# A change to a kernel

A Trainium2 kernel in raw Bass. Each change is traced through the code before it is run; then its result is given, and at the end why.

## The inputs

The reference program's inputs, by name, type and shape:

~~~text
x: float32 [16, 512, 128]
adj: float32 [512, 512]
L0_gnn_Wg0: float32 [128, 128]
L0_gnn_bg0: float32 [128]
L0_gnn_Wg1: float32 [128, 128]
L0_gnn_bg1: float32 [128]
L0_gnn_Wih: float32 [4, 512, 128]
L0_gnn_Whh: float32 [4, 512, 128]
L0_gnn_bih: float32 [4, 512]
L0_gnn_bhh: float32 [4, 512]
L1_gnn_alpha_train: float32 [512]
L1_gnn_w: float32 [128, 128]
L1_gnn_d: float32 [128]
L1_gnn_fc_in_w: float32 [128, 128]
L1_gnn_fc_in_b: float32 [128]
L2_gnn_W1: float32 [128, 128]
L2_gnn_b1: float32 [128]
L2_gnn_W2: float32 [128, 128]
L2_gnn_b2: float32 [128]
L3_gnn_W_lin: float32 [128, 128]
L3_gnn_W_val: float32 [128, 128]
L3_gnn_a: float32 [4, 32]
L3_gnn_W_out: float32 [128, 128]
L3_gnn_src: int32 [256]
L3_gnn_dst: int32 [256]
~~~

## The kernel

This version passes the check below. Parts that the changes do not touch are left out, as marked.

~~~python
from contextlib import ExitStack
import concourse.bass as bass
from concourse import mybir
F32 = mybir.dt.float32
I32 = mybir.dt.int32
ALU = mybir.AluOpType
ACT = mybir.ActivationFunctionType
AX = mybir.AxisListType
ds = bass.ds
P = 128
N = 512
C = N // P
B = 16
D = 128
TINY = 1e-30
HOUSE = N - 2
class Link:
    def __init__(self, eng, sem, lag=0):
        self.eng, self.sem, self.lag, self.n = eng, sem, lag, 0
    def __call__(self, ins):
        self.n += 1
        ins.then_inc(self.sem, 1)
        if self.n > self.lag:
            self.eng.wait_ge(self.sem, self.n - self.lag)
    def start(self, ins):
        self.n += 1
        ins.then_inc(self.sem, 1)
    def wait(self, back=0):
        self.eng.wait_ge(self.sem, self.n - back)
    def flush(self):
        self.eng.wait_ge(self.sem, self.n)
    def now(self, ins):
        self.n += 1
        ins.then_inc(self.sem, 1)
        self.flush()
    def restart(self):
        self.eng.sem_clear(self.sem)
        self.n = 0
def magnitude(dve, out, x):
    return dve.scalar_tensor_tensor(out=out, in0=x, scalar=-1.0, in1=x, op0=ALU.mult, op1=ALU.max)
def take(eng, sem, n=1):
    eng.wait_ge(sem, n)
    eng.sem_inc(sem, -n)
def allocators(nc, ctx):
    def sb(name, shape, dt=F32):
        return ctx.enter_context(nc.sbuf_tensor(name, shape, dt))
    def ps(name, shape, dt=F32):
        return ctx.enter_context(nc.psum_tensor(name, shape, dt))
    def sem(name):
        return ctx.enter_context(nc.semaphore(name))
    return sb, ps, sem
def laplacian(nc, k, adj, x, ins):
    with ExitStack() as ctx:
# ... lines 54 to 70 left out
        def _(sp):
# ... lines 72 to 74 left out
            def get(to, name, view):
                sp.dma_start(to, view(ins[name])).then_inc(k.weights_loaded, 16)
# ... lines 77 to 90 left out
            for i, name in enumerate(("L0_gnn_bg0", "L0_gnn_bg1", "L2_gnn_b2")):
                get(k.rows[:, i, :], name, lambda w: w.rearrange("(o r) -> o r", o=1))
            get(k.alpha[:], "L1_gnn_alpha_train", lambda w: w.rearrange("(o n) -> o n", o=1).broadcast_to([P, N]))
            for i, name in enumerate(("L3_gnn_src", "L3_gnn_dst")):
                get(k.edge_row[:, i, :], name, lambda w: w.rearrange("(o e) -> o e", o=1).broadcast_to([P, E]))
        @block.gpsimd
        def _(pool):
            link = Link(pool, pool_link)
            link(pool.memset(k.ones[:], 1.0))
            pool.affine_select(out=k.ident[:], in_=k.ones[:], compare_op=ALU.is_equal, fill=0.0, base=0,
                               pattern=[[-1, P]], channel_multiplier=1).then_inc(consts, 1)
            pool.iota(k.iota[:], pattern=[[1, N]], base=0, channel_multiplier=0,
                      allow_small_or_imprecise_dtypes=True).then_inc(consts, 1)
            pool.iota(k.node[:], pattern=[[P, C]], base=0, channel_multiplier=1,
                      allow_small_or_imprecise_dtypes=True).then_inc(consts, 1)
# ... lines 106 to 121 left out
        def _(act):
            act.wait_ge(deg_ready, 1)
            act.activation(sums[:, 5, :], sums[:, 4, :], ACT.Sqrt).then_inc(root_ready, 1)
        @block.vector
        def _(dve):
# ... lines 127 to 139 left out
            link(dve.tensor_tensor(deg, rows, cols, ALU.add))
            link(dve.tensor_tensor(deg, deg, diag, ALU.subtract))
            link(dve.tensor_scalar(good, deg, 0.0, None, ALU.is_gt))
            link(dve.tensor_tensor(deg, deg, good, ALU.mult))
            link(dve.tensor_tensor(deg, deg, good, ALU.subtract))
            dve.tensor_scalar(deg, deg, 1.0, None, ALU.add).then_inc(deg_ready, 1)
            dve.wait_ge(root_ready, 1)
            link(dve.reciprocal(inv, root))
            link(dve.tensor_tensor(inv, inv, deg, ALU.mult))
            link(dve.tensor_tensor(root, root, inv, ALU.add))
            link(dve.tensor_scalar(root, root, 0.5, None, ALU.mult))
            link(dve.reciprocal(inv, root))
            link(dve.tensor_tensor(inv, inv, good, ALU.mult))
            for c in range(C):
# ... lines 154 to 165 left out
NB = 32
DELTA = 2.0 ** -50
def tridiagonal(nc, k):
    with ExitStack() as ctx:
        sb, ps, sem = allocators(nc, ctx)
        BF16 = mybir.dt.bfloat16
        PARTS = 3
        A = sb("A", [P, C, N])
# ... lines 174 to 176 left out
        first = sb("first", [P, C, N])
        vwv = sb("vwv", [P, C, NB + 3, 4])
        x_parts = sb("x_parts", [P, C, PARTS], BF16)
        x_rest = sb("x_rest", [P, C])
        prod = sb("prod_x", [P, C, 2 * NB])
        xx = sb("xx", [P, 2, C])
        on_pairs = sb("x_on_pairs", [P, C, 2 * NB])
        on_pairs_sum = sb("x_on_pairs_sum", [P, 2 * NB + 4])
        ae_terms = sb("ae_terms", [P, C, 5])
        xx_sum = sb("xx_sum", [P, 2])
        prod_e = sb("prod_e", [P, C, 2 * NB + 1])
        corr_ae = sb("corr_ae", [P, 2, C])
        v_y_ae = sb("v_y_ae", [P, 2, C, PARTS + 1])
# ... lines 190 to 195 left out
        pp_sum = sb("pp_sum", [P, 2])
        sc = sb("sc", [P, 8])
        root = sb("root", [P, 1])
        tiny = sb("tiny", [P, 1])
        off_panel = sb("off_panel", [P, NB])
        tau_panel = sb("tau_panel", [P, NB])
        vw_t = sb("vw_t", [P, N])
        wv_t = sb("wv_t", [P, N])
        change = ps("change", [P, C, N])
        row_e = ps("row_e", [P, 2 * NB])
        coef = ps("coef", [P, 2 * NB + 4])
        product = ps("product", [P, C, PARTS])
        totals = ps("totals", [P, 4])
        set_up = sem("set_up")
        dve_did = sem("tri_dve_did")
        opened = sem("panel_opened")
        norm_ready = sem("norm_ready2")
        coef_ready = sem("coef_ready")
        row_ready = sem("row_ready2")
        product_ready = sem("product_ready")
        dot_ready = sem("dot_ready")
        root_ready = sem("root_ready2")
        e_ready = sem("e_ready")
        column_ready = sem("column_ready")
        vt_ready = sem("vt_ready")
        half_ready = sem("half_ready")
        turned_ready = sem("turned_ready")
        sides_ready = sem("sides_ready")
        change_ready = sem("change_ready")
        cast_ready = sem("cast_ready")
        panel_kept = sem("panel_kept")
        pool_link = sem("tri_pool_link")
        scaled_ready = sem("x_scaled_ready")
        side_ready = sem("side_ready")
        x0_ready = sem("x0_ready")
        parts_ready = sem("x_parts_ready")
        newest_ready = sem("newest_ready")
        block = ctx.enter_context(nc.Block())
        q, q2, sgn, inv_nb, tau, k2 = (sc[:, i:i + 1] for i in range(6))
        v1, v2 = totals[:, 0:1], totals[:, 1:2]
        panels = [(p, p * NB, min(NB, HOUSE - p * NB), p * NB // P) for p in range(N // NB)]
        pos = {}
        def window(c, start, steps):
            return vwv[:, c].rearrange("p j t -> p (j t)")[:, 8 + start:8 + start + 4 * steps]
        def norm_of(n):
            return totals[:, 2:4] if n >= 3 else change[:, 0, 0:2]
        @block.vector
        def _(dve):
            did = [0]
            def mark(ins, *name):
                did[0] += 1
                ins.then_inc(dve_did, 1)
                pos[name] = did[0]
            def after(*name):
                dve.wait_ge(dve_did, pos[name])
            def after_all():
                dve.wait_ge(dve_did, did[0])
            dve.wait_ge(set_up, 5)
            mark(dve.memset(vwv[:], 0.0), "clear")
            mark(dve.memset(v_y_ae[:], 0.0), "clear")
            mark(dve.tensor_scalar(A[:], k.neg[:], -1.0, None, ALU.mult), "A")
            after("clear")
            mark(dve.tensor_copy(vwv[:, :, 0, 2], first[:, :, 0]), "e", 0)
            after("A")
            mark(dve.tensor_tensor(y_scaled[:], A[:, :, 0], below[:, :, 0], ALU.mult), "x masked")
            after("x masked")
            mark(dve.scalar_tensor_tensor(out=vwv[:, :, 0, 1], in0=vwv[:, :, 0, 2], scalar=DELTA, in1=y_scaled[:],
                                          op0=ALU.mult, op1=ALU.add), "x", 0)
            mark(dve.scalar_tensor_tensor(out=x_parts[:, :, 0], in0=vwv[:, :, 0, 2], scalar=DELTA, in1=y_scaled[:],
                                          op0=ALU.mult, op1=ALU.add), "x0")
            after("x0")
            mark(dve.tensor_tensor(xx[:], vwv[:, :, 0, 1:3].rearrange("p c t -> p t c"),
                                   vwv[:, :, 0, 1].unsqueeze(1).broadcast_to([P, 2, C]), ALU.mult), "xx")
            mark(dve.tensor_tensor(x_rest[:], vwv[:, :, 0, 1], x_parts[:, :, 0], ALU.subtract), "x_rest")
            mark(dve.tensor_tensor(x_parts[:, :, 1], vwv[:, :, 0, 1], x_parts[:, :, 0], ALU.subtract), "x1")
            after("x1")
            mark(dve.tensor_tensor(x_parts[:, :, 2], x_rest[:], x_parts[:, :, 1], ALU.subtract), "x2", 0)
            mark(dve.tensor_reduce(xx_sum[:], xx[:], AX.X, ALU.add), "xx", 0)
            after_all()
            dve.sem_clear(dve_did)
            did[0] = 0
            dve.nop().then_inc(opened, 1)
            def split(p, c0):
                if c0 == C - 1:
                    return
                o = c0 * P
                n_casts = sum(2 * (C - pc0) for pp, _, _, pc0 in panels if pp < p and pc0 < C - 1)
                for i, r in enumerate(range(c0, C)):
                    dve.wait_ge(cast_ready, n_casts + i + 1)
                    mark(dve.tensor_tensor(rest[:, r, o:N], A[:, r, o:N], parts[:, 0, r, o:N], ALU.subtract), "rest", p, r)
                for i, r in enumerate(range(c0, C)):
                    dve.wait_ge(cast_ready, n_casts + (C - c0) + i + 1)
                    mark(dve.tensor_tensor(parts[:, 2, r, o:N], rest[:, r, o:N], parts[:, 1, r, o:N], ALU.subtract),
                         "split", p)
            rows_made = [0]
            def step(j, row, c0, last):
                n = C - c0
                here, there = j % 2, 1 - j % 2
                new = min(j, 2)
                x, e = vwv[:, c0:C, here, 1], vwv[:, c0:C, here, 2]
                x_next, e_next = vwv[:, c0:C, there, 1], vwv[:, c0:C, there, 2]
                s, alpha = norm_of(n)[:, 0:1], norm_of(n)[:, 1:2]
                nb, h = off_panel[:, j:j + 1], tau_panel[:, j:j + 1]
                mask = below[:, c0:C, row + 1]
                corr, ae = corr_ae[:, 0, c0:C], corr_ae[:, 1, c0:C]
                w = vwv[:, c0:C, 2 + j, 1]
                def scaled(out, first_pair, count, by):
                    return dve.tensor_tensor(out.rearrange("p c (j t) -> p c j t", t=2),
                                             vwv[:, c0:C, 2 + first_pair:2 + first_pair + count, 0:2],
                                             by.rearrange("p (j t) -> p j t", t=2).unsqueeze(1).broadcast_to([P, n, count, 2]),
                                             ALU.mult)
                dve.wait_ge(root_ready, row + 1)
                mark(dve.reciprocal(q, root[:]), "q")
                mark(dve.tensor_scalar(sgn, alpha, 0.0, 0.5, ALU.is_ge, ALU.subtract), "sgn")
                after("q")
                mark(dve.scalar_tensor_tensor(out=q2, in0=q, scalar=s, in1=root[:], op0=ALU.mult, op1=ALU.add), "q2")
                if j == 0:
                    dve.wait_ge(panel_kept, row // NB)
                    dve.wait_ge(column_ready, row + 1)
                    mark(dve.tensor_reduce(ae, prod_e[:, c0:C, 0:1], AX.X, ALU.add), "ae", row)
                after("q2")
                mark(dve.tensor_tensor(nb, q2, sgn, ALU.mult), "nb")
                after("nb")
                mark(dve.scalar_tensor_tensor(out=h, in0=nb, scalar=alpha, in1=s, op0=ALU.mult, op1=ALU.add), "h")
                mark(dve.scalar_tensor_tensor(out=v[:, c0:C], in0=e, scalar=nb, in1=x, op0=ALU.mult, op1=ALU.add), "v")
                dve.wait_ge(e_ready, row + 1)
                mark(dve.reciprocal(inv_nb, nb), "inv_nb")
                after("h")
                mark(dve.reciprocal(tau, h), "tau", row)
                if j:
                    dve.wait_ge(coef_ready, row - row // NB)
                    mark(scaled(prod[:, c0:C, 0:2 * j], 0, j, coef[:, 0:2 * j]), "prod")
                    mark(scaled(ae_terms[:, c0:C, 1:1 + 2 * new], j - new, new, coef[:, 2 * j:2 * j + 2 * new]), "ae_new")
                    after("prod")
                    mark(dve.tensor_reduce(corr, prod[:, c0:C, 0:2 * j], AX.X, ALU.add), "corr")
                    after("ae_new")
                    mark(dve.tensor_reduce(ae, ae_terms[:, c0:C, 0:1 + 2 * new], AX.X, ALU.add), "ae", row)
                else:
                    mark(dve.memset(corr, 0.0), "corr")
                after("corr")
                if n > 1:
                    after("ae", row)
                    mark(dve.tensor_tensor(v_y_ae[:, :, c0:C, PARTS], corr_ae[:, :, c0:C],
                                           v[:, c0:C].unsqueeze(1).broadcast_to([P, 2, n]), ALU.mult), "v_corr_ae")
                    dve.wait_ge(product_ready, row + 1)
                    mark(dve.tensor_tensor(v_y_ae[:, 0, c0:C, 0:PARTS], product[:, c0:C, :],
                                           v[:, c0:C].unsqueeze(2).broadcast_to([P, n, PARTS]), ALU.mult), "v_y")
                    mark(dve.tensor_reduce(y[:, c0:C], product[:, c0:C, :], AX.X, ALU.add), "y_base")
                    after("v_y")
                    mark(dve.tensor_reduce(pp_sum[:], v_y_ae[:, :, c0:C, :].rearrange("p t c i -> p t (c i)"), AX.X, ALU.add),
                         "pp", row)
                else:
                    dve.wait_ge(product_ready, row + 1)
                    mark(dve.tensor_tensor(corr, product[:, c0, 0:1], corr, ALU.add), "pp", row)
                if n > 1:
                    after("y_base")
                    mark(dve.tensor_tensor(y[:, c0:C], y[:, c0:C], corr, ALU.add), "whole", row)
                    whole = y[:, c0:C]
                else:
                    whole = corr
                    pos["whole", row] = pos["pp", row]
                if not last and j >= 2:
                    rows_made[0] += 1
                    dve.wait_ge(row_ready, rows_made[0])
                    mark(scaled(prod_e[:, c0:C, 1:1 + 2 * (j - 1)], 0, j - 1, row_e[:, 0:2 * (j - 1)]), "prod_e", row + 1)
                after("whole", row)
                mark(dve.scalar_tensor_tensor(out=y_scaled[:, c0:C], in0=whole, scalar=inv_nb, in1=mask, op0=ALU.mult,
                                              op1=ALU.mult), "y_scaled")
                if not last:
                    dve.wait_ge(column_ready, row + 2)
                    if j >= 2:
                        after("prod_e", row + 1)
                    mark(dve.tensor_reduce(ae_terms[:, c0:C, 0], prod_e[:, c0:C, 0:1 + 2 * max(j - 1, 0)], AX.X, ALU.add),
                         "ae_old", row + 1)
                after("y_scaled")
                mark(dve.scalar_tensor_tensor(out=y_scaled[:, c0:C], in0=e_next, scalar=-DELTA, in1=y_scaled[:, c0:C],
                                              op0=ALU.mult, op1=ALU.add), "y_kept")
                after("y_kept")
                dve.wait_ge(scaled_ready, row + 1)
                dve.wait_ge(dot_ready, row + 1)
                mark(dve.scalar_tensor_tensor(out=x_next, in0=x_scaled[:, c0:C], scalar=v1, in1=y_scaled[:, c0:C],
                                              op0=ALU.mult, op1=ALU.subtract), "x", row + 1)
                dve.wait_ge(half_ready, row + 1)
                mark(dve.scalar_tensor_tensor(out=k2, in0=nb, scalar=v2, in1=v1, op0=ALU.mult, op1=ALU.add), "k2")
                if n >= 3:
                    after("x", row + 1)
                    mark(dve.tensor_tensor(xx[:, :, c0:C], vwv[:, c0:C, there, 1:3].rearrange("p c t -> p t c"),
                                           x_next.unsqueeze(1).broadcast_to([P, 2, n]), ALU.mult), "xx")
                    after("xx")
                    mark(dve.tensor_reduce(xx_sum[:], xx[:, :, c0:C], AX.X, ALU.add), "xx", row + 1)
                dve.wait_ge(side_ready, row + 1)
                after("k2")
                mark(dve.scalar_tensor_tensor(out=w, in0=vt_half[:, c0:C], scalar=k2, in1=side[:, c0:C], op0=ALU.mult,
                                              op1=ALU.subtract), "w", row)
                if not last:
                    after("w", row)
                    x_on_pairs = on_pairs[:, c0:C, 0:2 * j + 2] if n > 1 else on_pairs_sum[:, 0:2 * j + 2].unsqueeze(1)
                    mark(dve.tensor_tensor(x_on_pairs.rearrange("p c (j t) -> p c j t", t=2), vwv[:, c0:C, 2:3 + j, 1:3],
                                           x_next.unsqueeze(2).unsqueeze(3).broadcast_to([P, n, j + 1, 2]), ALU.mult),
                         "on_pairs", row + 1)
                if n > 1 and not last:
                    after("on_pairs", row + 1)
                    mark(dve.tensor_reduce(on_pairs_sum[:, 0:2 * j + 2], on_pairs[:, c0:C, 0:2 * j + 2].rearrange("p c f -> p f c"),
                                           AX.X, ALU.add), "on_pairs", row + 1)
            changed = 0
            for p, base, steps, c0 in panels:
# ... lines 402 to 411 left out
                after_all()
                dve.sem_clear(dve_did)
                did[0] = 0
                dve.nop().then_inc(opened, 1)
# ... lines 416 to 419 left out
                if p + 1 < len(panels):
                    split(p + 1, panels[p + 1][3])
            after_all()
            for c in range(C):
                mark(dve.tensor_tensor(first[:, c, 0:P], A[:, c, c * P:(c + 1) * P], k.ident[:], ALU.mult), "diag")
            after("diag")
            mark(dve.tensor_scalar(first[:, 0, P:2 * P], k.ident[:], A[:, C - 1, N - 2:N - 1], None, ALU.mult), "last")
            after("last")
            dve.nop().then_inc(set_up, 1)
            dve.wait_ge(set_up, 7)
            dve.wait_ge(panel_kept, len(panels))
            mark(dve.tensor_copy(k.diag[:], change[:, 0, :]), "diag")
            mark(dve.tensor_copy(k.off[:, N - 2:N - 1], change[:, 1, P - 1:P]), "off")
            after_all()
        @block.gpsimd
        def _(pool):
            link = Link(pool, pool_link)
            link(pool.memset(below[:], 1.0))
            link(pool.affine_select(out=first[:], in_=below[:], compare_op=ALU.is_equal, fill=0.0, base=-1,
                                    pattern=[[P, C], [-1, N]], channel_multiplier=1))
            pool.affine_select(out=below[:], in_=below[:], compare_op=ALU.is_gt, fill=0.0, base=0,
                               pattern=[[P, C], [-1, N]], channel_multiplier=1).then_inc(set_up, 1)
            for t, value in ((k.refl, 0.0), (k.tau, 0.0), (k.off, 0.0), (tiny, TINY * 1e-6)):
                pool.memset(t[:], value).then_inc(set_up, 1)
            for p, base, steps, c0 in panels:
                n = C - c0
                pool.wait_ge(opened, p + 1)
                link(pool.memset(x_rest[:], 0.0))
                for j in range(steps):
                    row = base + j
                    here, there = j % 2, 1 - j % 2
                    x, x_next = vwv[:, c0:C, here, 1], vwv[:, c0:C, there, 1]
                    nb, whole = off_panel[:, j:j + 1], (y[:, c0:C] if n > 1 else corr_ae[:, 0, c0:C])
                    pool.wait_ge(dve_did, pos["tau", row])
                    link(pool.tensor_scalar(x_scaled[:, c0:C], x, tau, inv_nb, ALU.mult, ALU.mult))
                    pool.tensor_tensor(x_scaled[:, c0:C], x_scaled[:, c0:C], below[:, c0:C, row + 1], ALU.mult)\
                        .then_inc(scaled_ready, 1)
                    pool.wait_ge(dve_did, pos["ae", row])
                    link(pool.tensor_tensor(side[:, c0:C], corr_ae[:, 1, c0:C], nb.broadcast_to([P, n]), ALU.mult))
                    pool.wait_ge(dve_did, pos["whole", row])
                    pool.tensor_tensor(side[:, c0:C], side[:, c0:C], whole, ALU.add).then_inc(side_ready, 1)
                    if n > 1:
                        pool.wait_ge(x0_ready, row + 1)
                        link.start(pool.tensor_tensor(x_parts[:, c0:C, 1], x_next, x_parts[:, c0:C, 0], ALU.subtract))
                        link(pool.tensor_tensor(x_rest[:, c0:C], x_next, x_parts[:, c0:C, 0], ALU.subtract))
                        pool.tensor_tensor(x_parts[:, c0:C, 2], x_rest[:, c0:C], x_parts[:, c0:C, 1], ALU.subtract)\
                            .then_inc(parts_ready, 1)
        @block.tensor
        def _(pe):
            def norm(j, c0):
                n = C - c0
                if n >= 3:
                    pe.matmul(norm_of(n), k.ones[:], xx_sum[:], start=True, stop=True).then_inc(norm_ready, 1)
                    return
                for c in range(c0, C):
                    last = pe.matmul(norm_of(n), vwv[:, c, j % 2, 1:2].broadcast_to([P, P]), vwv[:, c, j % 2, 1:3],
                                     start=(c == c0), stop=(c == C - 1))
                last.then_inc(norm_ready, 1)
            def coefs(row, j):
                pe.wait_ge(newest_ready, row - row // NB)
                pe.wait_ge(dve_did, pos["on_pairs", row])
                used = 2 * j + 2 * min(j, 2)
                pe.matmul(coef[:, 0:used], k.ones[:], on_pairs_sum[:, 0:used], start=True, stop=True).then_inc(coef_ready, 1)
            def row_of(row, count):
                c = (row + 1) // P
                pe.matmul(row_e[:, 0:2 * count].rearrange("p (j t) -> p j t", t=2), first[:, c, row:row + 1].broadcast_to([P, P]),
                          vwv[:, c, 2:2 + count, 1:3], start=True, stop=True).then_inc(row_ready, 1)
            def products(c0, rows):
                for r in rows:
                    for c in range(c0, C):
                        for i in range(PARTS):
                            last = pe.matmul(product[:, r, 0:PARTS], parts[:, i, c, r * P:(r + 1) * P], x_parts[:, c, :],
                                             start=(c == c0 and i == 0), stop=(c == C - 1 and i == PARTS - 1))
                return last
            changed = 0
            pe.wait_ge(opened, 1)
            for p, base, steps, c0 in panels:
                n = C - c0
                for j in range(steps):
                    row = base + j
                    x_slot = j % 2
                    if row:
                        pe.wait_ge(e_ready, row)
                        pe.wait_ge(vt_ready, row)
                    if 2 <= j < steps - 1:
                        if j > 2:
                            pe.wait_ge(dve_did, pos["prod_e", row])
                        row_of(row + 1, j - 1)
                    if j:
                        pe.wait_ge(dve_did, pos["x" if n <= 2 else "xx", row])
                    norm(j, c0)
                    if j == 0:
                        pe.wait_ge(dve_did, pos["split", p] if n > 1 else pos["changed", p, C - 1])
                    if n > 1:
                        if row:
                            pe.wait_ge(parts_ready, row)
                        middle = c0 + n // 2
                        products(c0, range(c0, middle))
                        if j:
                            coefs(row, j)
                        products(c0, range(middle, C)).then_inc(product_ready, 1)
                    else:
                        pe.matmul(product[:, c0, 0:1], A[:, c0, c0 * P:N], vwv[:, c0, x_slot, 1:2],
                                  start=True, stop=True).then_inc(product_ready, 1)
                        if j:
                            coefs(row, j)
                    if n > 1:
                        pe.wait_ge(dve_did, pos["pp", row])
                        pe.matmul(totals[:, 0:2], k.ones[:], pp_sum[:], start=True, stop=True).then_inc(dot_ready, 1)
                    else:
                        pe.wait_ge(dve_did, pos["pp", row])
                        pe.matmul(totals[:, 0:2], v[:, c0:C].broadcast_to([P, P]), corr_ae[:, :, c0], start=True, stop=True)\
                            .then_inc(dot_ready, 1)
                o = c0 * P
                pe.wait_ge(vt_ready, base + steps)
                pe.wait_ge(dve_did, pos["w", base + steps - 1])
                for i in range(2):
                    for c in range(c0, C):
                        last = pe.transpose(change[0:4 * steps, i, c * P:(c + 1) * P], window(c, i, steps), k.ident[:])
                last.then_inc(turned_ready, 1)
                pe.wait_ge(sides_ready, 2 * (p + 1))
                for r in range(c0, C):
                    pe.matmul(change[:, r, o:N], vw_t[0:4 * steps, r * P:(r + 1) * P], wv_t[0:4 * steps, o:N],
                              start=True, stop=True).then_inc(change_ready, 1)
                pe.wait_ge(opened, p + 2)
            pe.wait_ge(set_up, 6)
            for c in range(C):
                pe.matmul(change[:, 0, c * P:(c + 1) * P], k.ones[:], first[:, c, 0:P], start=True, stop=True)
            pe.matmul(change[:, 1, 0:P], k.ones[:], first[:, 0, P:2 * P], start=True, stop=True).then_inc(set_up, 1)
        @block.scalar
        def _(act):
            def casts(p, c0, where):
                if c0 == C - 1:
                    return
                o = c0 * P
                for r in range(c0, C):
                    if p:
                        act.wait_ge(dve_did, pos["changed", p, r])
                    act.copy(parts[:, 0, r, o:N], A[:, r, o:N]).then_inc(cast_ready, 1)
                for r in range(c0, C):
                    act.wait_ge(dve_did, pos["rest", p, r])
                    act.copy(parts[:, 1, r, o:N], rest[:, r, o:N]).then_inc(cast_ready, 1)
            act.wait_ge(set_up, 5)
            act.wait_ge(opened, 1)
            for p, base, steps, c0 in panels:
                n = C - c0
                casts(p, c0, None)
                for j in range(steps):
                    row = base + j
                    if j == 0:
                        if n == 1:
                            act.wait_ge(dve_did, pos["changed", p, C - 1])
                        act.copy(prod_e[:, c0:C, 0], A[:, c0:C, row + 1]).then_inc(column_ready, 1)
                    act.wait_ge(norm_ready, row + 1)
                    act.activation(root[:], norm_of(n)[:, 0:1], ACT.Sqrt, bias=tiny[:]).then_inc(root_ready, 1)
                    act.copy(vwv[:, c0:C, 1 - j % 2, 2], first[:, c0:C, row + 1]).then_inc(e_ready, 1)
                    act.wait_ge(dve_did, pos["tau", row])
                    act.activation(vwv[:, c0:C, 2 + j, 0:3:2], v[:, c0:C].unsqueeze(2).broadcast_to([P, n, 2]), ACT.Copy,
                                   scale=tau).then_inc(vt_ready, 1)
                    act.wait_ge(vt_ready, row + 1)
                    act.activation(vt_half[:, c0:C], vwv[:, c0:C, 2 + j, 0], ACT.Copy, scale=0.5).then_inc(half_ready, 1)
                    if j + 1 < steps:
                        act.wait_ge(dve_did, pos["ae_old" if j else "ae", row])
                        act.copy(prod_e[:, c0:C, 0], A[:, c0:C, row + 2]).then_inc(column_ready, 1)
                    if n > 1:
                        act.wait_ge(dve_did, pos["x", row + 1])
                        act.copy(x_parts[:, c0:C, 0], vwv[:, c0:C, 1 - j % 2, 1]).then_inc(x0_ready, 1)
                    if j + 1 < steps:
                        c, new = (row + 2) // P, min(j + 1, 2)
                        act.wait_ge(dve_did, pos["w", row])
                        act.activation(on_pairs_sum[:, 2 * j + 2:2 * j + 2 + 2 * new].rearrange("p (j t) -> p j t", t=2),
                                       vwv[:, c, 3 + j - new:3 + j, 1:3], ACT.Copy, scale=first[:, c, row + 1:row + 2])\
                            .then_inc(newest_ready, 1)
                act.wait_ge(turned_ready, p + 1)
                act.copy(wv_t[0:4 * steps, c0 * P:N], change[0:4 * steps, 1, c0 * P:N]).then_inc(sides_ready, 1)
                act.activation(k.off[:, base:base + steps], off_panel[:, 0:steps], ACT.Copy, scale=-1.0)
                act.copy(k.tau[:, base:base + steps], tau_panel[:, 0:steps])
                act.copy(k.refl[:, c0:C, base:base + steps], vwv[:, c0:C, 2:2 + steps, 0])
                act.wait_ge(opened, p + 2)
                act.drain().then_inc(panel_kept, 1)
ROUNDS = 4
CUTS = 15
BLOCK = 8
SPLITS = (N // 32, N // 16, N // 8, N // 4, N // 2)
WEIGHT_LOADS = 23
class Unit:
    def __init__(self, n, s, nb, nw, first, slot, t, gate0):
        self.n, self.s, self.nb, self.nw, self.first, self.slot, self.t, self.gate0 = n, s, nb, nw, first, slot, t, gate0
        self.size = nb * nw
        self.gates = [g for g in range(4) if t or g != 1]
        self.last = t == s - 1
def recurrent_units():
    units, gate = [], 0
    for s, nb in ((1, 1), (2, 2), (3, 2), (4, 4)):
        for i in range(B // nb // 2):
            for t in range(s):
                for slot in range(2):
                    u = Unit(len(units), s, nb, N // s, (2 * i + slot) * nb, slot, t, gate)
                    gate += len(u.gates)
                    units.append(u)
    return units
def eigenvalues_and_recurrence(nc, k):
    L = C * CUTS
    H = N // 2
    BLOCKS = (1 + ROUNDS) * H // BLOCK
    BF16 = mybir.dt.bfloat16
    EXPONENT, TOP = 0x7F800000, 0x7F000000
    with ExitStack() as ctx:
# ... lines 628 to 665 left out
        both = ps("both_signs", [P, 2, N])
# ... lines 667 to 702 left out
        FUNCS = (ACT.Sigmoid, ACT.Sigmoid, ACT.Tanh, ACT.Sigmoid)
        COST_IH = {1: 0.9, 2: 1.2, 3: 1.2, 4: 1.5}
        shares = []
        def windows(u):
            return k.h[:, u.first:u.first + u.nb, u.t:u.t + u.s * (u.nw - 1) + 1:u.s]
        def written(u):
            before = [v.n for v in units if v.s == u.s - 1 and v.last and v.first < u.first + u.nb and u.first < v.first + v.nb]
            return max(before) + 1
        @block.tensor
        def _(pe):
# ... lines 713 to 739 left out
            def convolution():
                for i in range(B + 3):
# ... lines 742 to 749 left out
                    if 0 <= b < B:
                        pe.wait_ge(conv_done[0], b + 1)
                        if b:
                            pe.wait_ge(conv_done[1], b)
                        else:
                            pe.wait_ge(bias_ready, 2)
                        pe.matmul(ring[:, 1, :], k.w[:, 0, :], spread[:, b % 2, :], start=True, stop=False)
# ... lines 757 to 778 left out
            def recurrence():
                for u in units:
                    w = (u.s - 1) * 4
                    for p, g in enumerate(u.gates):
                        here = ring[:, (u.gate0 + p) % 4, 0:u.size]
                        if u.gate0 + p >= 4:
                            pe.wait_ge(gates_read, u.gate0 + p - 3)
                        elif p == 0:
                            pe.wait_ge(conv_done[3], B)
                        if p == 0 and u.s > 1 and u.t == 0:
                            pe.wait_ge(state_ready, written(u))
                        last = pe.matmul(here.rearrange("p (b w) -> p b w", w=u.nw), wih_t[:, w + g, :], windows(u),
# ... lines 791 to 795 left out
                        last.then_inc(gates_ready, 1)
                        yield 1, COST_IH[u.s] + (0.85 if u.t else 0.0)
            def background():
                yield from weights()
                yield from convolution()
                yield from recurrence()
            work = background()
            cost = 9 * 0.9 + 1.2 + 3.0 + B * 10.1 + sum(len(u.gates) * (COST_IH[u.s] + (0.85 if u.t else 0.0)) for u in units)
            spent, pieces = 0.0, 0
            def rows_of(b, way, s):
                return sign[:, b, way, s:s + BLOCK, :].rearrange("p s l -> p (s l)")
# ... lines 807 to 839 left out
        def _(act):
# ... lines 841 to 886 left out
            def squash(u):
                act.wait_ge(cell_ready, u.n + 1)
                act.activation(squashed[:, u.slot, 0:u.size], cell[:, u.slot, 0:u.size], ACT.Tanh).then_inc(tanh_ready, 1)
            def recurrence():
                act.wait_ge(bias_added, 1)
                for u in units:
                    w = (u.s - 1) * 4
                    for p, g in enumerate(u.gates):
                        act.wait_ge(gates_ready, u.gate0 + p + 1)
                        if p == 0 and u.n >= 2:
                            act.wait_ge(state_ready, u.n - 1)
                        act.activation(gate[:, u.slot, g, 0:u.size], ring[:, (u.gate0 + p) % 4, 0:u.size], FUNCS[g],
                                       bias=k.gate_bias[:, w + g:w + g + 1]).then_inc(gates_read, 1)
                        if p == 0 and u.n:
                            squash(units[u.n - 1])
                        yield 1
                squash(units[-1])
            def background():
                yield from weights()
                yield from convolution()
                yield from recurrence()
            work = background()
            pieces = 0
            for j in range(BLOCKS):
# ... lines 911 to 914 left out
                act.drain().then_inc(poly_free, 1)
                while j and pieces < shares[j - 1]:
                    pieces += next(work)
                take(act, both_full)
# ... lines 919 to 923 left out
        def _(pool):
# ... lines 925 to 932 left out
            def state_of(u):
                pool.wait_ge(tanh_ready, u.n + 1)
                og, th = gate[:, u.slot, 3, 0:u.size], squashed[:, u.slot, 0:u.size]
                if u.last:
                    pool.tensor_tensor(windows(u), og.rearrange("p (b w) -> p b w", w=u.nw),
                                       th.rearrange("p (b w) -> p b w", w=u.nw), ALU.mult).then_inc(state_ready, 1)
                else:
                    pool.tensor_tensor(state[:, u.slot, 0:u.size], og, th, ALU.mult).then_inc(state_ready, 1)
            for u in units:
# ... lines 942 to 948 left out
                if u.t == 0:
                    pool.tensor_tensor(c, ig, gg, ALU.mult).then_inc(cell_ready, 1)
                else:
                    link.start(pool.tensor_tensor(ab, ig, gg, ALU.mult))
                    link(pool.tensor_tensor(c, fg, c, ALU.mult))
# ... lines 954 to 956 left out
        def _(dve):
# ... lines 958 to 986 left out
            def sweep():
# ... lines 988 to 990 left out
                for i in range(H // BLOCK // 4):
                    for turn in range(4):
                        b = turn % 2
                        for s in range(BLOCK):
                            row = i * (4 * BLOCK) + (turn * BLOCK + s)
                            last = s == BLOCK - 1
                            for way in range(2):
                                pair(dve.scalar_tensor_tensor(out=term[:, way, :], in0=flat, scalar=rows[:, way, row:row + 1],
                                                              in1=poly[:, b, way, s + 1, :], op0=ALU.subtract, op1=ALU.mult))
                            if last:
                                pair(dve.tensor_scalar(size2[:], poly[:, b, :, s:s + 2, :].bitcast(I32), EXPONENT, None,
                                                       ALU.bitwise_and))
                            for way in range(2):
                                pair(dve.scalar_tensor_tensor(out=poly[:, b, way, s + 2, :], in0=poly[:, b, way, s, :],
                                                              scalar=off2[:, way, row:row + 1], in1=term[:, way, :],
                                                              op0=ALU.mult, op1=ALU.subtract))
                                if last and way == 0:
                                    pair(dve.tensor_tensor(size[:], size2[:, :, 0, :], size2[:, :, 1, :], ALU.max))
                                elif last:
                                    pair(dve.tensor_scalar(size[:], size[:], -1.0, float(TOP), ALU.mult, ALU.add))
                        pair.flush()
# ... lines 1012 to 1022 left out
                link(dve.tensor_scalar(m[1], m[1], e, None, ALU.mult))
                link(dve.tensor_tensor(m[0], m[0], m[1], ALU.subtract))
                for j, y in ((0, m[0]), (1, r0), (2, p1), (3, r1)):
                    link(dve.tensor_scalar(m[j], y, 0.0, 2.0, ALU.is_ge, ALU.mult))
# ... lines 1027 to 1061 left out
STEPS = 8
def diffusion_terms(nc, k):
    dt = 1.0 / STEPS
    from math import comb
    with ExitStack() as ctx:
# ... lines 1067 to 1069 left out
        scaled = sb("scaled_w", [P, D])
        W = sb("W", [P, D])
# ... lines 1072 to 1074 left out
        S, q, M = k.S, k.M, k.M
        bank = ps("diff_ps", [P, 8, N])
# ... lines 1077 to 1118 left out
        def _(act):
            act.activation(half[:], k.alpha[:], ACT.Sigmoid).then_inc(sig, 1)
        @block.tensor
        def _(pe):
            pe.wait_ge(dve_link, ready[1])
            pe.matmul(bank[:, 0, 0:D], k.sq_t[:, 0, :], scaled[:], start=True, stop=True).then_inc(pe_done, 1)
            for j in range(2, STEPS + 1):
                pe.wait_ge(dve_link, ready[j])
                pe.matmul(bank[:, j % 2, 0:D], W[:], power[:, j - 1, :], start=True, stop=True).then_inc(pe_done, 1)
            pe.wait_ge(dve_link, ready[STEPS + 2])
            for i in range(STEPS + 1):
                pe.matmul(bank[:, 2 + i // 4, (i % 4) * D:(i % 4 + 1) * D], k.w[:, 4, :], pi[:, i, :], start=True, stop=True)
                last = pe.matmul(bank[0:1, 5 + i // 4, (i % 4) * D:(i % 4 + 1) * D], k.cols[:, 33:34], pi[:, i, :],
                                 start=True, stop=True)
            last.then_inc(pe_done, 1)
def vectors_and_diffusion(nc, k):
    with ExitStack() as ctx:
# ... lines 1136 to 1142 left out
        bank = ps("horner_ps", [P, 8, N])
# ... lines 1144 to 1155 left out
        norm_ready = sem("norm_ready")
# ... lines 1157 to 1161 left out
        def _(pool):
            pool.wait_ge(top_ready, 1)
            pool.partition_all_reduce(one[:, 1:2], one[:, 0:1], P, bass.bass_isa.ReduceOp.max).then_inc(tops_ready, 1)
        ORDER = [("turn", c) for c in range(C)] + [("once", b) for b in range(4)]
# ... lines 1166 to 1188 left out
        def held(q, g, c):
            return acc[:, c, :, :] if g == 1 else k.x[:, c, q * 4:q * 4 + 4, :]
        def turned(b, j):
            return moved[:, j - 1, b % 4, :] if j else k.h[:, b, :]
# ... lines 1193 to 1228 left out
                    def ahead(c):
                        return pe.matmul(here, S3[:, c, nt * P:(nt + 1) * P],
                                         held(q, g + 1, c).rearrange("p b d -> p (b d)"), start=(c == 0),
                                         stop=(c == C - 1 and g == 1))
# ... lines 1233 to 1248 left out
        def _(act):
            for n, step in enumerate(ORDER):
                kind, i = step[0], step[1]
                here = bank[:, n % 8, :]
                if step == (B // 4 - 1, 1, 0):
                    act.wait_ge(norm_ready, 1)
                    act.activation(root[:], norm[:], ACT.Sqrt).then_inc(root_ready, 1)
                act.wait_ge(full, n + 1)
# ... lines 1257 to 1271 left out
        def _(dve):
# ... lines 1273 to 1327 left out
            link(dve.tensor_tensor(gam[:], k.vec[:], k.vec[:], ALU.mult))
            dve.tensor_reduce(norm[:], gam[:], AX.X, ALU.add).then_inc(norm_ready, 1)
            dve.tensor_copy(one[:, 0:1], k.lam[:, C - 1:C]).then_inc(top_ready, 1)
            dve.wait_ge(root_ready, 1)
# ... lines 1332 to 1336 left out
            def join(m, c):
                link(dve.tensor_scalar(se, k.off[:, m - 1:m], 0.0, 2.0, ALU.is_ge, ALU.mult))
                link(dve.tensor_scalar(se, se, -1.0, None, ALU.add))
                link(dve.tensor_tensor(ae, se, k.off[:, m - 1:m], ALU.mult))
                link(dve.tensor_tensor(a, k.vec[:, :, m - 1], norm[:], ALU.mult))
                link(dve.tensor_tensor(b, k.vec[:, :, m], norm[:], ALU.mult))
                link(dve.tensor_scalar(b, b, se, None, ALU.mult))
                link(dve.tensor_tensor(c, a, b, ALU.add))
                link(dve.tensor_tensor(d, a, b, ALU.subtract))
            def signs(out, x, factor=1.0):
                link(dve.tensor_scalar(out, x, 0.0, 2.0 * factor, ALU.is_ge, ALU.mult))
                link(dve.tensor_scalar(out, out, -factor, None, ALU.add))
# ... lines 1349 to 1382 left out
def back_transform(nc, k):
    LEVELS = 7
# ... lines 1385 to 1392 left out
        scaled = sb("scaled", [P, N])
# ... lines 1394 to 1401 left out
        def _(pool):
            pool.affine_select(out=upper[:], in_=k.ones[:], compare_op=ALU.is_gt, fill=0.0, base=0,
                               pattern=[[1, P]], channel_multiplier=-1).then_inc(consts, 1)
# ... lines 1405 to 1407 left out
            def mine(last):
                turn[0] += 1
                last.then_inc(pe_done, 1)
                pe.wait_ge(dve_done, turn[0])
# ... lines 1412 to 1452 left out
            def theirs():
                turn[0] += 1
                dve.wait_ge(pe_done, turn[0])
            def done():
                dve.drain().then_inc(dve_done, 1)
# ... lines 1458 to 1504 left out
        bank = ps("turn_back", [P, 4, N])
# ... lines 1506 to 1509 left out
        def _(pe):
            for b in range(B):
                if b >= 4:
                    pe.wait_ge(used, b - 3)
                for c in range(C):
                    last = pe.transpose(bank[:, b % 4, c * P:(c + 1) * P], k.h[:, b, c * P:(c + 1) * P], k.ident[:])
                last.then_inc(ready, 1)
        @block.vector
        def _(dve):
            for b in range(B):
                dve.wait_ge(ready, b + 1)
                xb = k.x[:, :, b, :]
                dve.tensor_tensor(xb, xb, bank[:, b % 4, :].rearrange("p (c d) -> p c d", d=D), ALU.add)\
                    .then_inc(used, 1)
def layer_norm(nc, k, tag, out=None):
    R = C * B
    with ExitStack() as ctx:
# ... lines 1527 to 1539 left out
        def _(act):
            for c in range(C):
                act.wait_ge(centred, c + 1)
                act.activation(sq[:, c], k.x[:, c], ACT.Square).then_inc(squared, 1)
            act.wait_ge(var_ready, 1)
            act.activation(root[:], var[:], ACT.Sqrt).then_inc(root_ready, 1)
        @block.vector
        def _(dve):
            link = Link(dve, dve_link)
            per = lambda t, c: t[:, c * B:(c + 1) * B]
            for c in range(C):
                link(dve.tensor_reduce(per(mean, c), k.x[:, c], AX.X, ALU.add))
                link(dve.tensor_scalar(per(mean, c), per(mean, c), 1.0 / D, None, ALU.mult))
                dve.tensor_tensor(k.x[:, c], k.x[:, c], per(mean, c).unsqueeze(2).broadcast_to([P, B, D]),
                                  ALU.subtract).then_inc(centred, 1)
            for c in range(C):
                dve.wait_ge(squared, c + 1)
# ... lines 1557 to 1564 left out
        def _(sp):
            if out is not None:
                for c in range(C):
                    sp.wait_ge(dve_link, 3 * C + 2 + c)
                    sp.dma_start(out[:, c * P:(c + 1) * P, :].rearrange("b p d -> p b d"), k.x[:, c]).then_inc(stored, 16)
                sp.wait_ge(stored, 16 * C)
# ... lines 1571 to 1573 left out
        bank = ps("turn_x", [P, 4, N])
# ... lines 1575 to 1579 left out
        def _(pe):
            for b in range(B):
                if b >= 4:
                    pe.wait_ge((used_dve, used_act)[b % 2], (b - 4) // 2 + 1)
                for c in range(C):
                    last = pe.transpose(bank[:, b % 4, c * P:(c + 1) * P], k.x[:, c, b, :], k.ident[:])
                last.then_inc(ready, 1)
        @block.vector
        def _(dve):
            for b in range(0, B, 2):
                dve.wait_ge(ready, b + 1)
                dve.tensor_copy(k.h[:, b, :], bank[:, b % 4, :]).then_inc(used_dve, 1)
        @block.scalar
        def _(act):
            for b in range(1, B, 2):
                act.wait_ge(ready, b + 1)
                act.copy(k.h[:, b, :], bank[:, b % 4, :]).then_inc(used_act, 1)
# ... lines 1597 to 1603 left out
        bank = [ps(f"sp{i}", [P, 2, N]) for i in range(4)]
# ... lines 1605 to 1669 left out
        def _(act):
            for b in range(B):
                act.wait_ge(ready[1], b + 1)
                if b >= 2:
                    act.wait_ge(ready[2], b - 1)
                act.activation(hid[:, b % 2, :], bank[1][:, b % 2, :], ACT.Relu, bias=k.cols[:, 32:33])\
                    .then_inc(done[1], 1)
E = 256
HEADS = 4
EC = E // P
def attention(nc, k):
    DH = D // HEADS
# ... lines 1682 to 1716 left out
        def _(pool):
            pool.memset(a_cols[:], 0.0).then_inc(pool_done, 1)
# ... lines 1719 to 1721 left out
            def theirs():
                turn[0] += 1
                pe.wait_ge(dve_done, turn[0])
            def mine(last):
                last.then_inc(pe_done, 1)
# ... lines 1727 to 1809 left out
        def _(act):
            act.wait_ge(to_act, 1)
            act.activation(log_row[:], tmp[:, 0, :], ACT.Ln).then_inc(act_done, 1)
            act.wait_ge(to_act, 2)
            act.activation(score[:], top[:], ACT.Exp).then_inc(act_done, 1)
# ... lines 1815 to 1818 left out
            def theirs():
                turn[0] += 1
                dve.wait_ge(pe_done, turn[0])
            def mine():
                dve.drain().then_inc(dve_done, 1)
# ... lines 1824 to 1934 left out
        k.alpha = sb("alpha", [P, N])
# ... lines 1936 to 1944 left out
            k.tau = sb("tau", [P, N])
# ... lines 1946 to 1957 left out
                k.S = sb("S", [P, C, N])
# ... lines 1959 to 1968 left out
def kernel(**inputs):
# ... lines 1970 to 1975 left out
    for name in inputs:
        a = _np.ascontiguousarray(inputs[name])
        arrays[name + "_dram"] = a
        ins[name] = nc.dram_tensor(name + "_dram", a.shape, _mybir.dt.from_np(a.dtype), kind="ExternalInput").ap()
    out = nc.dram_tensor("out_dram", (16, 512, 128), _mybir.dt.float32, kind="ExternalOutput").ap()
# ... lines 1981 to 1984 left out
~~~

## The check

Each version is built for the chip and then run in the instruction-level simulator with its race detector on. The run must end, and the outputs must be finite and agree with the reference within bounds. A version can fail by a data race, a semaphore race, a deadlock, NaN or inf, wrong values, a read of memory that it has not written, or a refusal by the build. The simulator fills memory that was never written with NaN and refuses most reads of bytes that still belong to an earlier tile.

## Change 1, to the kernel above

~~~diff
--- before.py
+++ after.py
@@ -231,7 +231,7 @@
         parts_ready = sem("x_parts_ready")
         newest_ready = sem("newest_ready")
         block = ctx.enter_context(nc.Block())
-        q, q2, sgn, inv_nb, tau, k2 = (sc[:, i:i + 1] for i in range(6))
+        q, q2, sgn, inv_nb, tau, k2, half_alpha = (sc[:, i:i + 1] for i in range(7))
         v1, v2 = totals[:, 0:1], totals[:, 1:2]
         panels = [(p, p * NB, min(NB, HOUSE - p * NB), p * NB // P) for p in range(N // NB)]
         pos = {}
@@ -304,28 +304,37 @@
                                              vwv[:, c0:C, 2 + first_pair:2 + first_pair + count, 0:2],
                                              by.rearrange("p (j t) -> p j t", t=2).unsqueeze(1).broadcast_to([P, n, count, 2]),
                                              ALU.mult)
+                def pair_terms():
+                    dve.wait_ge(coef_ready, row - row // NB)
+                    mark(scaled(prod[:, c0:C, 0:2 * j], 0, j, coef[:, 0:2 * j]), "prod")
                 dve.wait_ge(root_ready, row + 1)
                 mark(dve.reciprocal(q, root[:]), "q")
                 mark(dve.tensor_scalar(sgn, alpha, 0.0, 0.5, ALU.is_ge, ALU.subtract), "sgn")
                 after("q")
                 mark(dve.scalar_tensor_tensor(out=q2, in0=q, scalar=s, in1=root[:], op0=ALU.mult, op1=ALU.add), "q2")
+                after("sgn")
+                mark(dve.tensor_tensor(half_alpha, sgn, alpha, ALU.mult), "half_alpha")
                 if j == 0:
                     dve.wait_ge(panel_kept, row // NB)
                     dve.wait_ge(column_ready, row + 1)
                     mark(dve.tensor_reduce(ae, prod_e[:, c0:C, 0:1], AX.X, ALU.add), "ae", row)
+                elif n <= 2:
+                    pair_terms()
                 after("q2")
                 mark(dve.tensor_tensor(nb, q2, sgn, ALU.mult), "nb")
+                after("half_alpha")
+                mark(dve.scalar_tensor_tensor(out=h, in0=q2, scalar=half_alpha, in1=s, op0=ALU.mult, op1=ALU.add), "h")
+                if j and n > 2:
+                    pair_terms()
                 after("nb")
-                mark(dve.scalar_tensor_tensor(out=h, in0=nb, scalar=alpha, in1=s, op0=ALU.mult, op1=ALU.add), "h")
                 mark(dve.scalar_tensor_tensor(out=v[:, c0:C], in0=e, scalar=nb, in1=x, op0=ALU.mult, op1=ALU.add), "v")
-                dve.wait_ge(e_ready, row + 1)
-                mark(dve.reciprocal(inv_nb, nb), "inv_nb")
+                if j:
+                    mark(scaled(ae_terms[:, c0:C, 1:1 + 2 * new], j - new, new, coef[:, 2 * j:2 * j + 2 * new]), "ae_new")
                 after("h")
                 mark(dve.reciprocal(tau, h), "tau", row)
+                dve.wait_ge(e_ready, row + 1)
+                mark(dve.reciprocal(inv_nb, nb), "inv_nb", row)
                 if j:
-                    dve.wait_ge(coef_ready, row - row // NB)
-                    mark(scaled(prod[:, c0:C, 0:2 * j], 0, j, coef[:, 0:2 * j]), "prod")
-                    mark(scaled(ae_terms[:, c0:C, 1:1 + 2 * new], j - new, new, coef[:, 2 * j:2 * j + 2 * new]), "ae_new")
                     after("prod")
                     mark(dve.tensor_reduce(corr, prod[:, c0:C, 0:2 * j], AX.X, ALU.add), "corr")
                     after("ae_new")
@@ -450,7 +459,7 @@
                     here, there = j % 2, 1 - j % 2
                     x, x_next = vwv[:, c0:C, here, 1], vwv[:, c0:C, there, 1]
                     nb, whole = off_panel[:, j:j + 1], (y[:, c0:C] if n > 1 else corr_ae[:, 0, c0:C])
-                    pool.wait_ge(dve_did, pos["tau", row])
+                    pool.wait_ge(dve_did, pos["inv_nb", row])
                     link(pool.tensor_scalar(x_scaled[:, c0:C], x, tau, inv_nb, ALU.mult, ALU.mult))
                     pool.tensor_tensor(x_scaled[:, c0:C], x_scaled[:, c0:C], below[:, c0:C, row + 1], ALU.mult)\
                         .then_inc(scaled_ready, 1)
@@ -513,16 +522,17 @@
                     if n > 1:
                         if row:
                             pe.wait_ge(parts_ready, row)
-                        middle = c0 + n // 2
-                        products(c0, range(c0, middle))
+                        middle = c0 + (1 if n > 2 else 0)
+                        if n > 2:
+                            products(c0, range(c0, middle))
                         if j:
                             coefs(row, j)
                         products(c0, range(middle, C)).then_inc(product_ready, 1)
                     else:
+                        if j:
+                            coefs(row, j)
                         pe.matmul(product[:, c0, 0:1], A[:, c0, c0 * P:N], vwv[:, c0, x_slot, 1:2],
                                   start=True, stop=True).then_inc(product_ready, 1)
-                        if j:
-                            coefs(row, j)
                     if n > 1:
                         pe.wait_ge(dve_did, pos["pp", row])
                         pe.matmul(totals[:, 0:2], k.ones[:], pp_sum[:], start=True, stop=True).then_inc(dot_ready, 1)
~~~

### Trace

1. The hunks in order:
- `sc` view list: adds `half_alpha`, column 6 of `sc` `[P, 8]`.
- `step`: `pair_terms()` wraps the `coef_ready` wait and the `prod` multiply. `half_alpha` is added. `h` is built from `q2` and `half_alpha`, ahead of `v`. `prod` moves before `nb` for n <= 2 and j > 0, and after `h` for n > 2. `ae_new` moves between `v` and `tau`. `inv_nb` and the `e_ready` wait move after `tau`, and `inv_nb` is named with its row.
- Pool: the first `dve_did` wait of a row becomes `pos["inv_nb", row]`.
- PE: `middle` becomes c0+1 for n > 2 and c0 for n = 2. `coefs` goes before the product matmul for n = 1.

2. `half_alpha` column. `sc` has 8 columns and `range(7)` takes 0 to 6, so nothing grows. Its writer is `tensor_tensor(half_alpha, sgn, alpha)` after `after("sgn")`. Its reader is `h`, after `after("half_alpha")`. `alpha` is a PSUM `[P, 1]` view and `sgn` is in SBUF. The Trainium skill's PSUM page allows a VectorE instruction one tensor input from PSUM, and this has one. `h` has `in0=q2` in SBUF, pointer scalar `half_alpha` in SBUF and `in1=s` in PSUM: again one. Legal.

3. Value of `h`. Old: (q2·sgn)·alpha + s. New: q2·(sgn·alpha) + s. `sgn` is ±0.5, so both orders scale by a power of two exactly, and the results agree outside the subnormal range. No wrong value arises here.

4. Same-engine read after write on DVE. The marks of a row run: q, sgn, q2, half_alpha, then (j = 0) ae or (j > 0, n <= 2) prod, then nb, h, then (n > 2) prod, then v, ae_new, tau, inv_nb. `dve_did` counts in that order.
- `h` needs q2 and half_alpha. The wait on half_alpha covers q2, which has the smaller position.
- `v` needs nb: `after("nb")` stands directly before it. Its `e` was covered by the previous row's `e_ready` wait, and its `x` by the previous row's later waits.
- `tau` needs h: `after("h")`.
- `inv_nb` needs nb: waited before `v`.
- `y_scaled` reads `inv_nb` after `after("whole", row)`, whose position is later.
- `corr` needs prod: `after("prod")`, and `prod` has been marked in this row on both j > 0 paths. `ae` needs ae_new: `after("ae_new")`.

5. Does `ae_new` read `coef` without a wait? It runs only with j > 0, and `pair_terms()` has then run on either branch (`elif n <= 2` or `if j and n > 2`) earlier on the same queue. The counts: row 1 waits for 1. Row 31 waits for 31. Row 33 waits for 33-1 = 32, and the PE has issued 31 in panel 0 plus 1. Row 509 waits for 509-15 = 494, which is 15·31 + 29. They match.

6. Are the pairs in `vwv` complete when `prod` reads them earlier than before? Slot 1 of pair j-1 is `w`, and the previous step, not last, ran `after("w", row)`. Slot 0 is written by ACT's `vt`. The previous step waited `half_ready`, which ACT raises only after `act.wait_ge(vt_ready, row + 1)`. Both are settled before this row begins. ACT's write for the current row goes to pair j only, which `prod` and `ae_new` do not touch. In row 5, prod reads pairs 0..4, ae_new reads pairs 3 and 4, and ACT writes pair 5.

7. Overwrites. `prod` was last read by `corr` of the previous row, which was waited. `ae_terms[1:]` was last read by that row's `ae`; `after("ae", row)` covers n > 1, and for n = 1 `after("whole", row)`, a later position, covers it. `v` was last read by ACT's `vt` and, for n = 1, by the PE dot; `half_ready` and `dot_ready` were waited in the previous row. `tau` and `inv_nb` were last read by Pool, whose `scaled_ready` was waited. All are closed.

8. Could the earlier `coef_ready` wait close a cycle, since DVE now holds `tau` back until the PE has done `coefs`? For row r, j > 0, the PE needs first: `e_ready` r and `vt_ready` r (ACT, row r-1), `prod_e` r (DVE, row r-1), `x` or `xx` r (row r-1), `parts_ready` r (Pool in its row r-1 loop, after `x0_ready`), `newest_ready` (ACT in row r-1 after `w`) and `on_pairs` r (row r-1). None needs `tau` of row r. `norm` is issued before `coefs`, and `root_ready` follows from it through ACT. ACT ends its row r-1 work before it waits for `norm_ready` r+1, and that work needs no mark of row r. Trial at r = 1: DVE finishes row 0 through `on_pairs` 1; ACT does x0 and newest; Pool does the parts; PE does norm, one product block, coefs. No cycle. With n = 1, `coefs` before the product matmul waits on the same row r-1 marks. With j = 0 there is no coef wait.

9. Does delaying `e_ready` past `tau` expose anyone? `tau` releases ACT's `vt`, which reads `v` and `tau`; `v` has a smaller position than `tau` and has completed when the count reaches it. ACT issues the `e_ready` copy before its wait for `tau`, so the DVE wait is met without DVE's help. `e_next` is read by DVE in `y_kept`, after the wait, and by PE under its own `e_ready` wait.

10. Pool. `pos["inv_nb", row]` exists because the mark now carries `row`, and the vector block is traced before the gpsimd block. It lies above `tau`, so both scalars and `nb` are complete. For j = 0, `pos["ae", row]` lies below `nb`, yet Pool has already waited for `inv_nb` before `side` reads `nb`. `inv_nb` does not wait on Pool's current row, so this wait is met.

11. PSUM banks. `norm_of(n)` is `totals[:, 2:4]` for n >= 3 or `change[:, 0, 0:2]`. DVE's last reads of it, `half_alpha` and `h`, come before `tau`. The next PE write to `totals` is the dot, after `pp`, which is later. The next norm waits for `x` or `xx` of row+1, later still. ACT's read ended before `root_ready`, which precedes every DVE read. While DVE reads `coef`, the PE writes `product`: as before the change for n > 1, newly so for n = 1. The four-bank `change` plus four small tensors suggests a bank each; allocation itself is not printed. `coef` is rewritten only after `on_pairs` of a later row, later than `prod` and `ae_new`.

12. PE product ranges. n = 4: rows c0, then c0+1..c0+3. n = 3: as before. n = 2: range(c0, C), both blocks after coefs, not empty. Every block r is made once, with its own start and stop, and no group stays open across `coefs`. One `product_ready` per row in each case. For n = 1 the matmul still has its increment and the same inputs, already waited. Its old `product` value was read by `pp`, before `x`. Fine.

13. Clearing `dve_did`. No wait on it became later than the row's closing chain: Pool's `inv_nb` wait precedes `scaled_ready`, which DVE waits before `x`. PE's `on_pairs` wait precedes `coef_ready`. Lines 402 to 411, part of the panel end, are left out and unchanged. The count rises by one per row, 32 a panel.

14. Weighing. No step left a fault open. The riskiest new access is DVE's earlier read of `coef` and the newest pair in `vwv`, ahead of `tau`. It is closed by `dve.wait_ge(coef_ready, row - row // NB)` together with the previous row's `half_ready` wait and `after("w", row)`. The Pool side is closed by `pos["inv_nb", row]`. The forecast is that the version passes.

Verdict before the run: it passes the check (chance of passing: 92 in 100).

### Result

The version passed the check. It also gave the right result on a Trainium2 chip.

## Why change 1 passed

A near version failed with a data race:

~~~text
PsumBankConflict: PSUM bank conflict (core 0): DVE READ(totals) and the earlier Activation READ(totals) both use PSUM bank 7, partitions 0-31, and nothing orders them: the earlier instruction is Activation instruction #11 and engine DVE is only synchronized with Activation instructions through #9.
Prior Instruction I-52753 : ACT Activation wait:S[norm_ready2]>=1 out=[dt.float32@root_set:[[1, 128], [1, 1]]] in=[dt.float32@totals_set+2:[[4, 128], [1, 1]], dt.float32@tiny_set:[[1, 128], [1, 1]], 1, 0] func=ActivationFunctionType.Sqrt  update:S[root_ready2]++1
[cut]
~~~

From that version to this one:

~~~diff
--- before.py
+++ after.py
@@ -308,12 +308,11 @@
                     dve.wait_ge(coef_ready, row - row // NB)
                     mark(scaled(prod[:, c0:C, 0:2 * j], 0, j, coef[:, 0:2 * j]), "prod")
-                dve.wait_ge(norm_ready, row + 1)
+                dve.wait_ge(root_ready, row + 1)
+                mark(dve.reciprocal(q, root[:]), "q")
                 mark(dve.tensor_scalar(sgn, alpha, 0.0, 0.5, ALU.is_ge, ALU.subtract), "sgn")
+                after("q")
+                mark(dve.scalar_tensor_tensor(out=q2, in0=q, scalar=s, in1=root[:], op0=ALU.mult, op1=ALU.add), "q2")
                 after("sgn")
                 mark(dve.tensor_tensor(half_alpha, sgn, alpha, ALU.mult), "half_alpha")
-                dve.wait_ge(root_ready, row + 1)
-                mark(dve.reciprocal(q, root[:]), "q")
-                after("q")
-                mark(dve.scalar_tensor_tensor(out=q2, in0=q, scalar=s, in1=root[:], op0=ALU.mult, op1=ALU.add), "q2")
                 if j == 0:
                     dve.wait_ge(panel_kept, row // NB)
@@ -324,4 +323,5 @@
                 after("q2")
                 mark(dve.tensor_tensor(nb, q2, sgn, ALU.mult), "nb")
+                after("half_alpha")
                 mark(dve.scalar_tensor_tensor(out=h, in0=q2, scalar=half_alpha, in1=s, op0=ALU.mult, op1=ALU.add), "h")
                 if j and n > 2:
~~~

The place where the near version broke is the norm pair. For n >= 3, `norm_of(n)` is `totals[:, 2:4]`. ACT reads its first column for the Sqrt, and DVE reads `alpha` for `sgn` and for the new `half_alpha`. The Trainium skill's PSUM page says two engines on one bank and quadrant at once collide, reads against reads included, and different columns do not help.

Here `dve.wait_ge(root_ready, row + 1)` stands before `q`, `sgn`, `half_alpha`, `q2` and `h`. The Sqrt itself raises `root_ready`, so ACT has finished reading before DVE touches the bank.

The near version waited only for `norm_ready` ahead of `sgn` and `half_alpha`, and for `root_ready` after them. `norm_ready` comes from the PE and orders nothing between the two readers. The message shows this: ACT's Sqrt waits `S[norm_ready2]>=1`, reads `totals_set+2` and updates `root_ready2`, while DVE is synchronized with ACT only through #9, not #11. The DVE instruction is cut from the message; it is likely `sgn` of row 0.

The other moves hold too. `pair_terms()` keeps the `coef_ready` wait before both reads of `coef`. Pool waits for `pos["inv_nb", row]` before it uses `inv_nb`.

The trace in hindsight. The forecast was right. Step 11 decided it: "ACT's read ended before root_ready, which precedes every DVE read". Step 14 ranked the `coef` read as riskiest instead; the near run broke at `totals`.

Step 11, "The next norm waits for `x` or `xx` of row+1": false at j = 0, since that wait is under `if j:`; `pe.wait_ge(opened, p + 2)` orders it there.

Step 13, "32 a panel": the last panel has min(32, 510 - 480) = 30 rows, so 30.

Step 7, "`tau` and `inv_nb` were last read by Pool": ACT's `vt` also reads `tau`, covered by `half_ready`, and `y_scaled` reads `inv_nb`, covered by `after("y_scaled")`. For n > 1 the step also leaves out DVE's own reads of `v` in `v_corr_ae` and `v_y`, covered by `after("v_y")`.

Step 13 left the panel end unseen. The pass settles that doubt for the simulator; the chip gave the right result.

To carry over. When a change adds or moves a PSUM read on one engine, check that it is ordered with the other engine's reader of that bank and not only with the matmul that filled it, because two reads in one bank and quadrant also collide.
